# A change to a kernel

A Trainium2 kernel in raw Bass. Each change is traced through the code before it is run; then its result is given, and at the end why.

## The inputs

From the reference program:

~~~python
kernel_name = 'mk_rec_standalone_d1_rec_r8_f56a24'
_drawn_inputs = setup_inputs
def setup_inputs(seed: int=0):
    np.random.seed(seed)
    _w = jnp.asarray
    def _rec_inputs():
        import jax
        import jax.numpy as jnp
        _rk = jax.random.key(seed)
        r_users = jax.random.randint(jax.random.fold_in(_rk, 1), (1024,), 19, 49991, jnp.int32)
        return r_users
    r_users = _rec_inputs()
    def _L0_rec_setup():
        import jax, jax.numpy as jnp
        import numpy as np
        NUM_USERS = 6250
        NUM_ITEMS = 12500
        N_NODES = NUM_USERS + NUM_ITEMS
        NNZ = 250000
        LATENT = 64
        MINI = 16
        N_LAYERS = 3
        BATCH = 1024
        def _propagate(all_emb, rows, cols, vals):
            acc = all_emb
            x = all_emb
            for _ in range(N_LAYERS):
                x = jax.ops.segment_sum(vals[:, None] * x[cols], rows, num_segments=N_NODES)
                acc = acc + x
            return acc / (N_LAYERS + 1)
        def _upsample_nearest(x):
            idx = jnp.arange(LATENT) * MINI // LATENT
            return x[:, idx]
        key = jax.random.key(seed)
        ks = jax.random.split(key, 10)
        return {'emb_user': 0.1 * jax.random.normal(ks[0], (NUM_USERS, LATENT), jnp.float32), 'emb_item': 0.1 * jax.random.normal(ks[1], (NUM_ITEMS, LATENT), jnp.float32), 'bias_user': jnp.zeros((NUM_USERS, 1), jnp.float32), 'bias_item': jnp.zeros((NUM_ITEMS, 1), jnp.float32), 'mm_emb_user': 0.1 * jax.random.normal(ks[2], (NUM_USERS, MINI), jnp.float32), 'mm_emb_item': 0.1 * jax.random.normal(ks[3], (NUM_ITEMS, MINI), jnp.float32), 'graph_vals': jax.random.uniform(ks[4], (NNZ,), jnp.float32) / 32.0, 'users': jax.random.randint(ks[5], (BATCH,), 0, NUM_USERS, jnp.int32), 'graph_rows': jax.random.randint(ks[6], (NNZ,), 0, N_NODES, jnp.int32), 'graph_cols': jax.random.randint(ks[7], (NNZ,), 0, N_NODES, jnp.int32)}
    _L0_rec_all = _L0_rec_setup()
    _L0_rec_in = {k: v for k, v in _L0_rec_all.items() if k in ('emb_user', 'emb_item', 'bias_user', 'bias_item', 'mm_emb_user', 'mm_emb_item', 'graph_vals', 'graph_rows', 'graph_cols')}
    del _L0_rec_all
    return {'r_users': r_users, 'L0_rec_emb_user': _L0_rec_in['emb_user'], 'L0_rec_emb_item': _L0_rec_in['emb_item'], 'L0_rec_bias_user': _L0_rec_in['bias_user'], 'L0_rec_bias_item': _L0_rec_in['bias_item'], 'L0_rec_mm_emb_user': _L0_rec_in['mm_emb_user'], 'L0_rec_mm_emb_item': _L0_rec_in['mm_emb_item'], 'L0_rec_graph_vals': _L0_rec_in['graph_vals'], 'L0_rec_graph_rows': _L0_rec_in['graph_rows'], 'L0_rec_graph_cols': _L0_rec_in['graph_cols']}
def setup_inputs(seed=0):
    import zlib
    import numpy as np
    out = dict(_drawn_inputs(seed))
    spreads = {'L0_rec_bias_user': (0.0, 0.44), 'L0_rec_bias_item': (0.0, 0.1)}
    factors = {'L0_rec_emb_user': 8.0,
     'L0_rec_emb_item': 8.0,
     'L0_rec_mm_emb_user': 8.0,
     'L0_rec_mm_emb_item': 8.0,
     'L0_rec_graph_vals': 8.0}
    for name, (base, spread) in spreads.items():
        noise = np.random.default_rng([zlib.crc32(name.encode()), seed]).standard_normal(out[name].shape)
        drawn = base * np.exp(spread * noise) if base else spread * noise
        out[name] = jnp.asarray(drawn.astype(out[name].dtype))
    for name, factor in factors.items():
        out[name] = (out[name] * factor).astype(out[name].dtype)
    return out
~~~

## The kernel

This version passes the check below. Parts that the changes do not touch are left out, as marked.

~~~python
import itertools
from contextlib import ExitStack
import concourse.bass as bass
from concourse import mybir
FP32 = mybir.dt.float32
BF16 = mybir.dt.bfloat16
I32 = mybir.dt.int32
U16 = mybir.dt.uint16
U8 = mybir.dt.uint8
ALU = mybir.AluOpType
ACT = mybir.ActivationFunctionType
AX = mybir.AxisListType
P = 128
USERS, ITEMS, F, MINI = 6250, 12500, 64, 16
NODES = USERS + ITEMS
NNZ = 250000
BATCH = 1024
LAYERS = 3
TILES = -(-NODES // P)
LOG_N = 18
WIDE = (1 << LOG_N) // P
LOG_WIDE = LOG_N - 7
T = 1960
LAST_E = NNZ - (P - 1) * T
EVEN_P = (P - 1) // 16 * 16
FILL_ROW = 255 * P
LIFT = 24
SENTINEL = -float(1 << 100)
SUPERS = -(-TILES // 2)
BLOCK = 4
CHUNK = P * BLOCK
RUNS = TILES + 2
PAD = BLOCK - 1
PER_SUPER = PAD * (RUNS - 1) + CHUNK - 1
REAL = -(-(NNZ + SUPERS * PER_SUPER) // CHUNK)
DUMMIES = REAL * CHUNK - NNZ
EXTRA = DUMMIES - SUPERS * PER_SUPER
NEVER = 1.0e6
HALF = 64
ROWS_M = 3 * HALF
MWIDE = 16 * ROWS_M
CHUNKS_M = 4 * ROWS_M
SKIP = CHUNKS_M - REAL
CH0 = SKIP // 4 * 4
CHUNKS = CHUNKS_M - CH0
BODIES = CHUNKS // 16
REST = CHUNKS - BODIES * 16
HALVES = 2 * BODIES + 1
HALF_LOADS = [HALVES, HALVES - 1]
SENT_ROWS = [16 * (8 * BODIES + REST), 16 * 8 * BODIES]
DUOS = CHUNKS // 2
P0 = CH0 // 4
B_FIRST = (2 * HALF * 1024 - DUMMIES) // WIDE
B_EDGE = 2 * HALF * 1024 - DUMMIES - B_FIRST * WIDE
B_LEN = (HALF - B_FIRST) * WIDE
assert CH0 % 4 == 0 and REST == 4 and 0 < B_EDGE < WIDE
OFFSET = (SKIP - CH0) * P
RAISE = 1 << 17
SPARE = CHUNKS * P + 1
MARKS = SUPERS * (RUNS + 1)
MARK_COLS = -(-MARKS // P)
MARK_FIRST, ROW_FIRST, ROW_NEXT, DEST_AT = 10, 114, 119, 124
PIECE_P = [(P0, HALF, HALF + P0), (HALF, 2 * HALF, 0), (2 * HALF, ROWS_M, 2 * HALF)]
UB = 64
MOST_BLOCKS = (NNZ + SUPERS * (PAD * TILES + PAD)) // BLOCK
UNITS = -(-(MOST_BLOCKS + TILES * UB) // UB)
IU = 8
ITERS = -(-UNITS // IU)
ITERS += ITERS % 2
GOTS = 4
LOADS = [-(-(ITERS - g) // GOTS) for g in range(GOTS)]
UNITS = ITERS * IU
assert (ITERS - 2) % GOTS == 0
UCOLS = -(-UNITS // P)
POSTS = UNITS * UB
PARTS = 3
ROW = PARTS * BLOCK * F // 2 + BLOCK // 2
HROW = ROW // 2
assert POSTS % P == 0 and (POSTS // P) % 4 == 0
HG = 14
PAIRS = HG // 2
HIST = T // HG
assert HIST * HG == T and HIST % 2 == 0
VALUES = TILES + 1
PASSES = [(k, [j for j in range(k - 1, -1, -1) if j >= 7] if k > LOG_WIDE else [],
           [j for j in range(k - 1, -1, -1) if j < 7 or k <= LOG_WIDE]) for k in range(1, LOG_N + 1)]
PLACE_ONE = {9: 0, 10: 1, 0: 2, 1: 3, 2: 4, 3: 5, 4: 6, 5: 7, 6: 8, 7: 9, 8: 10}
PLACE_TWO = {16: 0, 17: 1, 11: 2, 12: 3, 13: 4, 14: 5, 15: 6, 9: 7, 10: 8, 7: 9, 8: 10}
STEPS, TURN = [], {}
# ... lines 90 to 95 left out
SORT_STEPS = len(STEPS)
TURNED = [sum(t <= n for t in TURN) for n in range(SORT_STEPS + 1)]
AT = [(n + TURNED[n]) % 2 for n in range(SORT_STEPS + 1)]
OWN_MASK = [t + 1 for t in TURN]
SUBS = [n - sum(m < n for m in OWN_MASK) for n in range(SORT_STEPS + 1)]
WITHIN = {2: 0, 3: 1, 4: 2, 5: 3, 6: 4, 7: 5, 8: 6, 0: 7, 1: 8}
UTILES = -(-USERS // P)
U_LANES = USERS - (UTILES - 1) * P
I_FIRST = UTILES * P - USERS
I_TILES = (NODES // P) - UTILES
I_LAST = NODES - (NODES // P) * P
SIDE = ITEMS // 2
SIDE_TILES = [(USERS + a * SIDE) // P for a in range(2)]
SIDE_LANES = [USERS + a * SIDE - t * P for a, t in enumerate(SIDE_TILES)]
SIDE_TURNS = SIDE_TILES[1] - SIDE_TILES[0] + 1
GROUPS = [(q, min(q + 4, SIDE_TURNS)) for q in range(0, SIDE_TURNS, 4)]
PIECES = [(0, 24), (24, SIDE_TURNS)]
TOT_DONE = 1 + 2 * len(PIECES)
assert SIDE_TILES[1] + SIDE_TURNS == TILES
SPLIT = 21
SPLITS = TILES // SPLIT
assert SPLITS * SPLIT == TILES
XT = PARTS * F
NB = 500
MT = BATCH // P
RATINGS = [(c, min(NB, SIDE - c)) for c in range(0, SIDE, NB)]
def build(nc, users, emb_u, emb_i, bias_u, bias_i, mm_u, mm_i, vals, rows, cols, out):
    lanes_d = nc.dram_tensor("lanes_d", [1, CHUNKS_M * CHUNK], BF16)
    dummies_d = nc.dram_tensor("dummies_d", [1, B_LEN], I32)
    marks_at = nc.dram_tensor("marks_at", [1, MARK_COLS * P], I32)
    marks_value = nc.dram_tensor("marks_value", [1, MARK_COLS * P], FP32)
    places = nc.dram_tensor("places", [SPARE + MARK_COLS * P, 1], FP32)
    lasts_d = nc.dram_tensor("lasts_d", [1, P], FP32)
    carry_d = nc.dram_tensor("carry_d", [1, P], FP32)
    dest_d = nc.dram_tensor("dest_d", [1, CHUNKS * P], I32)
    posts = nc.dram_tensor("posts", [POSTS + CHUNKS * P, ROW], FP32)
    unit_map = nc.dram_tensor("unit_map", [P, UCOLS], I32)
    user_rows = nc.dram_tensor("user_rows", [P * UTILES, F], FP32)
    out_v = out.rearrange("(p m) (a n) -> p m a n", m=MT, a=2)
    posts_flat = posts.rearrange("r w -> (r w)")
    with ExitStack() as ctx:
        def sb(name, shape, dt):
            return ctx.enter_context(nc.sbuf_tensor(name, shape, dt))
        def sem(name):
            return ctx.enter_context(nc.semaphore(name))
        store = sb("store", [P, (TILES + 1) * XT // 2], FP32)
        new = sb("new", [P, (TILES + IU - 1) * F], FP32)
        total = sb("total", [P, TILES * F], FP32)
        ring = sb("ring", [P, 10400], FP32)
        new3 = new[:, :].rearrange("p (t f) -> p t f", f=F)
        total3 = total[:, :].rearrange("p (t f) -> p t f", f=F)
        xparts = store[:, :].bitcast(BF16).rearrange("p (t x f) -> p t x f", x=PARTS, f=F)
# ... lines 148 to 152 left out
        rows_i = total[:, 0:T].bitcast(I32)
        cols_i = total[:, T:2 * T].bitcast(I32)
        hot_words = HG * (SUPERS + VALUES) // 2
        hots = [total[:, 2 * T + s * hot_words:2 * T + (s + 1) * hot_words].bitcast(BF16) for s in range(2)]
        col_b = total[:, 7028:7028 + T // 2].bitcast(BF16)
        row_b = total[:, 8008:8008 + T // 2].bitcast(BF16)
        mini = ring[:, 0:TILES * MINI].rearrange("p (t m) -> p t m", m=MINI)
        bits_a = ring[:, 2400:2400 + T].bitcast(I32)
        bits_b = ring[:, 4400:4400 + T].bitcast(I32)
        value_no = ring[:, 6400:6400 + VALUES].bitcast(BF16).rearrange("p (v c) -> p v c", c=2)
        nom_i = ring[0:SUPERS, 7500:7650].bitcast(I32)
        each_i = ring[0:SUPERS, 7660:7660 + PER_SUPER].bitcast(I32)
        run_i = ring[0:SUPERS, 8620:8620 + PAD * (RUNS - 1)].bitcast(I32)
        edge_f = ring[0:1, 9100:9100 + B_EDGE]
        edge_i = ring[0:1, 9800:9800 + EXTRA].bitcast(I32)
        def table(a, n, rows_=SUPERS):
            return total[0:rows_, a:a + n]
        W = RUNS + 1
# ... lines 171 to 259 left out
        psum = ctx.enter_context(nc.psum_tensor("psum", [P, 8, 512], FP32))
# ... lines 261 to 267 left out
        s_blank = sem("s_blank")
# ... lines 269 to 272 left out
        s_emb = sem("s_emb")
        s_mini = sem("s_mini")
        s_x0 = sem("s_x0")
# ... lines 276 to 357 left out
        def of_side(a, g):
            first, last = GROUPS[g]
            lo = max(first * P, SIDE_LANES[a])
            hi = min(last * P, SIDE_LANES[a] + SIDE)
            return lo - first * P, hi - first * P, lo - SIDE_LANES[a], hi - SIDE_LANES[a]
        def copy_side(engine_copy, a, g):
            lo, hi, to, end = of_side(a, g)
            rows_a = slice(a * F, (a + 1) * F)
            return engine_copy(items_t[rows_a, to:end], psum[rows_a, g % 4, lo:hi])
        def pair(of, bit, way):
            at = (PLACE_ONE if way == 1 else PLACE_TWO)[bit]
            v = of[:, 0:WIDE].rearrange("p (a w c) -> p a w c", w=2, c=1 << at)
            return [v[:, :, 0, :]], [v[:, :, 1, :]]
        def bank_of(of, b):
            return of[:, b * 512:(b + 1) * 512].rearrange("p (i q) -> p i q", q=4)
        def bank_turned(b, way):
            if way == "out":
                return psum[:, 4 + b, :].rearrange("p (i q) -> p i q", q=4)
            return psum[:, 4 + b, :].rearrange("p (q i) -> p i q", q=4)
        def bank_natural(bank):
            return bank.rearrange("p (q m z) -> p q z m", q=4, z=4)
        def merged(of, bit, way):
            if way == 2 and bit == 10:
                cuts = ((0, WIDE, WIDE // 2), (WIDE, MWIDE, HALF))
            elif way == 2:
                cuts = ((0, MWIDE, 512 if bit == 9 else 1 << (bit - LOG_WIDE)),)
            else:
                cuts = ((0, MWIDE, 1 << WITHIN[bit]),)
            views = [of[:, a:b].rearrange("p (a w c) -> p a w c", w=2, c=c) for a, b, c in cuts]
            return [v[:, :, 0, :] for v in views], [v[:, :, 1, :] for v in views]
        def group(of, g):
            if g == 2:
                return [of[:, WIDE:MWIDE].rearrange("p (k o s) -> p o k s", o=2, s=HALF)]
            return [of[:, 0:WIDE].rearrange("p (o k s) -> p o k s", o=2, s=P)[:, :, :, g * HALF:(g + 1) * HALF]]
        def by_row(of, p):
            if p == 2 * HALF:
                return of[:, WIDE:MWIDE].rearrange("p (k o s) -> p s o k", o=2, s=HALF)
            s, n = (HALF + P0, HALF - P0) if p == P0 else (0, HALF)
            return of[:, 0:WIDE].rearrange("p (o k s) -> p s o k", o=2, s=P)[:, s:s + n, :, :]
        MSTEPS_HIGH = [16, 15, 14, 13, 12, 11, 10, 9]
        MSTEPS_LOW = [8, 7, 6, 5, 4, 3, 2, 1, 0]
        TURNS = 2 * (LOG_N - LOG_WIDE)
        KEY_SORTED = SORT_STEPS + 4 * TURNS
        KEY_M1 = KEY_SORTED + 6
        KEY_HIGH = KEY_M1 + 2 + len(MSTEPS_HIGH)
        KEY_M2 = KEY_HIGH + 6
        KEY_LOW = KEY_M2 + len(MSTEPS_LOW)
        KEY_M3 = KEY_LOW + 6
        LOAD_HIGH = SORT_STEPS + 2 + len(MSTEPS_HIGH)
        LOAD_LOW = LOAD_HIGH + len(MSTEPS_LOW)
# ... lines 408 to 413 left out
        AT_SORTED = AT[SORT_STEPS]
        SUBS_SORTED = SUBS[SORT_STEPS] - SORT_STEPS - 2
        MASKS_SORTED = SUBS[SORT_STEPS]
        AT_M1 = 1 - AT_SORTED
        AT_HIGH = (AT_M1 + 1 + len(MSTEPS_HIGH)) % 2
        AT_M2 = 1 - AT_HIGH
        AT_LOW = (AT_M2 + len(MSTEPS_LOW)) % 2
        AT_M3 = 1 - AT_LOW
        MERGES = [(SORT_STEPS + 2 + q, j, 2, KEY_M1 + 2 + q, (AT_M1 + 1 + q) % 2) for q, j in enumerate(MSTEPS_HIGH)]
        MERGES += [(LOAD_HIGH + q, j, 1, KEY_M2 + q, (AT_M2 + q) % 2) for q, j in enumerate(MSTEPS_LOW)]
        AHEADS = SORT_STEPS + 1 + len(MSTEPS_HIGH) + len(MSTEPS_LOW)
        block = ctx.enter_context(nc.Block())
        @block.sync
        def _(sp):
            sp.wait_ge(s_blank, 1)
            for a, b in ((0, EVEN_P), (EVEN_P, P - 1)):
                sp.dma_start(rows_i[a:b, :], rows[a * T:b * T].rearrange("(p t) -> p t", t=T)).then_inc(s_rows, 16)
            sp.dma_start(rows_i[P - 1:P, 0:LAST_E], rows[(P - 1) * T:NNZ].rearrange("(p t) -> p t", p=1)).then_inc(s_rows, 16)
            sp.wait_ge(s_blank, 2)
            for a, b in ((0, EVEN_P), (EVEN_P, P - 1)):
                sp.dma_start(cols_i[a:b, :], cols[a * T:b * T].rearrange("(p t) -> p t", t=T)).then_inc(s_cols, 16)
            sp.dma_start(cols_i[P - 1:P, 0:LAST_E], cols[(P - 1) * T:NNZ].rearrange("(p t) -> p t", p=1)).then_inc(s_cols, 16)
            sp.wait_ge(s_blank, 4)
            for dst, ue, ie, s in ((new3, emb_u, emb_i, s_emb), (mini, mm_u, mm_i, s_mini)):
                sp.dma_start(dst[:, 0:UTILES - 1, :], ue[0:(UTILES - 1) * P, :].rearrange("(t p) f -> p t f", p=P)).then_inc(s, 16)
                sp.dma_start(dst[0:U_LANES, UTILES - 1, :], ue[(UTILES - 1) * P:USERS, :]).then_inc(s, 16)
                sp.dma_start(dst[U_LANES:P, UTILES - 1, :], ie[0:I_FIRST, :]).then_inc(s, 16)
                sp.dma_start(dst[:, UTILES:UTILES + I_TILES, :], ie[I_FIRST:I_FIRST + I_TILES * P, :].rearrange("(t p) f -> p t f", p=P)).then_inc(s, 16)
                sp.dma_start(dst[0:I_LAST, TILES - 1, :], ie[I_FIRST + I_TILES * P:ITEMS, :]).then_inc(s, 16)
            sp.wait_ge(s_blank, 5)
            sp.dma_start(places[0:CHUNKS * P, :].rearrange("(p c) o -> p (c o)", p=P), blank[:, 0:CHUNKS]).then_inc(s_noplaces, 16)
            per = POSTS // P // 4
            posts_v = posts[0:POSTS, :].rearrange("(p k r) w -> p k (r w)", p=P, r=4)
            for a, b in ((0, per // 4), (per // 4, per // 2), (per // 2, 3 * per // 4), (3 * per // 4, per)):
                sp.dma_start(posts_v[:, a:b, :], blank.rearrange("p (o w) -> p o w", o=1).broadcast_to([P, b - a, 4 * ROW])).then_inc(s_zeroed, 16)
            sp.wait_ge(s_uword, 1)
            sp.dma_start(unit_map[:, :], unit_word[:, :]).then_inc(s_umap, 16)
# ... lines 451 to 454 left out
            sp.dma_start(dummies_d[0:1, B_EDGE:B_EDGE + SUPERS * PER_SUPER].rearrange("o (c e) -> (o c) e", e=PER_SUPER), key_n).then_inc(s_dkout, 16)
            sp.dma_start(dummies_d[0:1, B_LEN - EXTRA:B_LEN], edge_i).then_inc(s_dkout, 16)
            sp.wait_ge(s_dkout, 48)
            halves = dummies_d.rearrange("o (p h e) -> (o p) h e", h=2, e=1024)
            for h in range(2):
                sp.dma_start(b_raw.bitcast(I32)[h * HALF + B_FIRST:(h + 1) * HALF, :], halves[:, h, :]).then_inc(s_bload, 16)
            sp.wait_ge(s_tabled, 1)
            sp.dma_start(marks_at[0:1, 0:MARKS].rearrange("o (s w) -> (o s) w", w=W), mark_at_i[:, :]).then_inc(s_tabout, 16)
            sp.dma_start(marks_value[0:1, 0:MARKS].rearrange("o (s w) -> (o s) w", w=W), mark_value).then_inc(s_tabout, 16)
            sp.dma_start(marks_at[0:1, MARKS:], spare_i[:, :]).then_inc(s_tabout, 16)
            sp.dma_start(marks_value[0:1, MARKS:], zeros[0:1, 0:MARK_COLS * P - MARKS]).then_inc(s_tabout, 16)
            sp.wait_ge(s_tabout, 64)
            sp.dma_start(spot_i[:, :], marks_at.rearrange("o (p k) -> (o p) k", p=P)).then_inc(s_tabin, 16)
# ... lines 468 to 493 left out
            for layer in range(LAYERS):
# ... lines 495 to 497 left out
                def lanes(i, h, n):
                    for b in range(n // 4):
                        sp.wait_ge(s_hots, i * 8 + (layer * DUOS + h * 4 + b * 2 + 2))
                        sp.sem_inc(s_sppace, 1)
                        sp.dma_start(idx[b], lanes_d[0:1, bass.ds(i * (16 * CHUNK) + (CH0 + h * 8 + b * 4) * CHUNK, 4 * CHUNK)].broadcast_to([P, 4 * CHUNK])).then_inc(s_idx[b], 16)
                with sp.Fori(0, BODIES) as i:
                    for h in range(2):
# ... lines 505 to 508 left out
                def load(i, g):
                    t = i * GOTS + (layer * ITERS + g)
                    sp.wait_ge(s_unit, t + 1)
                    sp.sem_inc(s_sppace, 1)
                    sp.dma_start(got[g], posts_flat[bass.ds(i * (GOTS * IU * UB * ROW) + g * IU * UB * ROW, IU * UB * ROW)].rearrange(
                        "(u p w) -> p u w", u=IU, w=HROW)).then_inc(s_got[g], 16)
# ... lines 515 to 519 left out
            bias_rows = bias_i.rearrange("(a o n) -> a o n", a=2, o=1)
            sp.dma_start(item_bias[0], bias_rows[0].broadcast_to([P, SIDE])).then_inc(s_bias[0], 16)
            sp.wait_ge(s_tot, 1)
            sp.dma_start(user_rows.rearrange("(p t) f -> p (t f)", p=P), user_sums).then_inc(s_urows, 16)
            sp.wait_ge(s_tot, TOT_DONE)
            sp.dma_start(item_bias[1], bias_rows[1].broadcast_to([P, SIDE])).then_inc(s_bias[1], 16)
            for j, (c, w) in enumerate(RATINGS):
                for m in range(MT):
# ... lines 528 to 532 left out
        def _(act):
            act.wait_ge(s_blank, 3)
            for a, b in ((0, EVEN_P), (EVEN_P, P - 1)):
                act.dma_start(vals_f[a:b, :], vals[a * T:b * T].rearrange("(p t) -> p t", t=T)).then_inc(s_vals, 16)
            act.dma_start(vals_f[P - 1:P, 0:LAST_E], vals[(P - 1) * T:NNZ].rearrange("(p t) -> p t", p=1)).then_inc(s_vals, 16)
            act.dma_start(who[:, :], users.rearrange("(p m) -> p m", m=MT)).then_inc(s_who, 16)
            def ahead(n):
                if n:
                    act.wait_ge(s_load, n)
                else:
                    act.wait_ge(s_vals, 48)
                    act.wait_ge(s_blank, 4)
                if TURNED[n]:
                    act.wait_ge(s_lturn, 4 * TURNED[n])
                nc.scalar.activation(loads[1 - AT[n]][:, 0:WIDE], loads[AT[n]][:, 0:WIDE], ACT.Copy).then_inc(s_ahead, 1)
            def mask_of(n):
                act.wait_ge(s_greater, SUBS[n] + 1)
                if n >= 2:
                    act.wait_ge(s_load, n - 1)
                nc.scalar.activation(masks[n % 2].bitcast(FP32), greater[SUBS[n] % 2], ACT.Relu).then_inc(s_mask, 1)
            def bring_keys(n):
                for b in range(2):
                    act.wait_ge(s_turned, 8 * (TURNED[n] - 1) + b + 1)
                    nc.scalar.activation(bank_of(keys[AT[n]], b), bank_turned(b, TURN[n]), ACT.Copy).then_inc(s_key, 1)
            def bring_loads(n):
                act.wait_ge(s_load, n)
                for b in range(4):
                    act.wait_ge(s_turned, 8 * (TURNED[n] - 1) + 4 + b + 1)
                    nc.scalar.activation(bank_of(loads[AT[n]], b), bank_turned(b, TURN[n]), ACT.Copy).then_inc(s_lturn, 1)
# ... lines 562 to 575 left out
            def ahead_m(n, at):
                act.wait_ge(s_load, n)
                nc.scalar.activation(loads[1 - at], loads[at], ACT.Copy).then_inc(s_ahead, 1)
# ... lines 579 to 581 left out
            def mask_m(n):
                act.wait_ge(s_greater, SUBS_SORTED + n + 1)
                act.wait_ge(s_load, n - 1)
                nc.scalar.activation(mmasks[n % 2].bitcast(FP32), greater_m[n % 2], ACT.Relu).then_inc(s_mask, 1)
# ... lines 586 to 599 left out
                    mask_m(LOAD_HIGH + n + 1)
            act.wait_ge(s_load, LOAD_LOW)
            for b in range(6):
                act.wait_ge(s_turned, TN_M3 + 6 + b + 1)
                nc.scalar.activation(loads[AT_M3][:, b * 512:(b + 1) * 512], psum[:, 6 + b % 2, :], ACT.Copy).then_inc(s_lturn, 1)
            act.wait_ge(s_decoded, 1)
            act.wait_ge(s_x0, 1)
            act.wait_ge(s_zeroed, 64)
            def cast_one(layer, q):
                a, b = q * SPLIT, (q + 1) * SPLIT
                nc.scalar.activation(xparts[:, a:b, 0, :], new3[:, a:b, :], ACT.Copy).then_inc(s_x1, 1)
            def cast_two(layer, q):
                a, b = q * SPLIT, (q + 1) * SPLIT
                act.wait_ge(s_xr, layer * SPLITS + q + 1)
                nc.scalar.activation(xparts[:, a:b, 1, :], rest[q % 2], ACT.Copy).then_inc(s_x2, 1)
# ... lines 615 to 623 left out
                def refill(i, h, first, n):
                    if layer or not first:
                        act.wait_ge(s_scat[h], i * 128 + layer * SENT_ROWS[h])
                    at = bass.ds(i * 16 + h * 8, n)
                    nc.scalar.activation(dring[:, h, 0:n], dest_m[:, at], ACT.Copy)
                    nc.scalar.activation(msg_lanes[:, h * 16:h * 16 + 2 * n, :], lanes_m[:, at, :].rearrange("p s (a e) -> p (s a) e", e=2), ACT.Copy)
                def take_apart(i, first, pairs=8):
                    for d in range(pairs):
                        s = d % 2
                        if d % 4 == 0:
                            refill(i, d // 4, first, min(8, 2 * pairs - 2 * d))
                        act.wait_ge(s_scaled, i * 8 + (layer * DUOS + d + 5))
                        nc.scalar.activation(msg_parts[:, 0, 4 * d:4 * d + 4, :], scaled_high[s], ACT.Copy).then_inc(s_high, 1)
                        for k, scale in enumerate((2.0 ** -15, 2.0 ** -23)):
                            last = nc.scalar.activation(digits[s][:, k, :], scaled_byte[s][k], ACT.Copy, scale=scale)
                        last.then_inc(s_digits, 1)
# ... lines 640 to 644 left out
                def copy_lanes(i, g):
                    act.wait_ge(s_got[g], i * 16 + (layer * LOADS[g] + 1) * 16)
                    nc.scalar.activation(lanes_c[g], lanes_t[g], ACT.Copy).then_inc(s_laned, 1)
# ... lines 648 to 652 left out
            for g in range(len(GROUPS)):
                act.wait_ge(s_turns, g + 1)
                copy_side(lambda to, of: nc.scalar.activation(to, of, ACT.Copy), 0, g).then_inc(s_side[0], 1)
            act.wait_ge(s_uemb, 16 * MT)
            nc.scalar.activation(ustage, who_emb.rearrange("p m (o f) -> p m o f", o=1).broadcast_to([P, MT, 2, F]),
# ... lines 658 to 665 left out
        def _(pool):
            pool.iota(iota_i[:, :], pattern=[[1, RUNS]], base=0, channel_multiplier=0).then_inc(s_const, 1)
            pool.iota(lane_i[:, :], pattern=[[1, 1]], base=0, channel_multiplier=1).then_inc(s_const, 1)
            pool.iota(unit_no[:, :], pattern=[[1, UCOLS]], base=0, channel_multiplier=UCOLS).then_inc(s_const, 1)
            pool.iota(nom_i[:, 0:RUNS], pattern=[[PAD, RUNS]], base=0, channel_multiplier=PER_SUPER).then_inc(s_const, 1)
            pool.iota(nom_i[:, RUNS:RUNS + 1], pattern=[[1, 1]], base=PER_SUPER, channel_multiplier=PER_SUPER).then_inc(s_const, 1)
            pool.iota(each_i, pattern=[[1, PER_SUPER]], base=0, channel_multiplier=PER_SUPER).then_inc(s_const, 1)
            pool.iota(run_i.rearrange("p (r e) -> p r e", e=PAD), pattern=[[1, RUNS - 1], [0, PAD]], base=256 * (1 + LIFT),
                      channel_multiplier=256).then_inc(s_const, 1)
            pool.memset(edge_f, SENTINEL).then_inc(s_const, 1)
            pool.memset(blank, 0.0).then_inc(s_const, 1)
            def greater_of(n):
                k, j, way = STEPS[n]
                low, high = pair(keys[AT[n]], j, way)
                if n:
                    pool.wait_ge(s_key, n + 4 * TURNED[n])
                if j == k - 1 and k <= LOG_WIDE:
                    pool.wait_ge(s_flipped, k)
                if SUBS[n] >= 2:
                    pool.wait_ge(s_mask, SUBS[n] - 1)
                nc.gpsimd.tensor_tensor(greater[SUBS[n] % 2].rearrange("p (a c) -> p a c", c=low[0].shape[2]), low[0], high[0],
                                        ALU.subtract).then_inc(s_greater, 1)
            for n in range(SORT_STEPS):
                if n not in OWN_MASK:
                    greater_of(n)
                if n == MARK_FIRST - 1:
                    pool.iota(order_i, pattern=[[1, CHUNKS]], base=-OFFSET - RAISE, channel_multiplier=CHUNKS).then_inc(s_orders, 1)
                    pool.wait_ge(s_noplaces, 16)
                    pool.wait_ge(s_tabin, 32)
                k = n - MARK_FIRST
                if 0 <= k < MARK_COLS:
                    pool.indirect_dma_start(
                        out=places[:, :], out_offset=bass.IndirectOffsetOnAxis(ap=spot_i[:, k:k + 1], axis=0),
                        in_=spot_v[:, k:k + 1], in_offset=None).then_inc(s_placed, 16)
            for n, j, way, keyed, at in MERGES:
                low, high = merged(keys[at], j, way)
                pool.wait_ge(s_key, keyed)
                pool.wait_ge(s_mask, n - 2 - SORT_STEPS + MASKS_SORTED + 1)
                done = 0
                for a, b in zip(low, high):
# ... lines 706 to 708 left out
                last.then_inc(s_greater, 1)
            pool.wait_ge(s_zeroed, 64)
            for layer in range(LAYERS):
                done = layer * CHUNKS
                def scatter(i, chunks):
                    for n in range(chunks):
                        h, c = n // 8, n % 8
                        if n % 2 == 0:
                            pool.wait_ge(s_msg, i * 8 + (layer * DUOS + n // 2 + 1))
                        pool.sem_inc(s_pace, 1)
                        pool.indirect_dma_start(
                            out=posts[:, :], out_offset=bass.IndirectOffsetOnAxis(ap=dring[:, h, c:c + 1], axis=0),
                            in_=msg[:, n, :], in_offset=None).then_inc(s_scat[h], 16)
                with pool.Fori(0, BODIES) as i:
                    scatter(i, 16)
                scatter(BODIES, REST)
                pool.wait_ge(s_taken, (layer + 1) * SPLITS)
                pool.memset(new[:, :], 0.0).then_inc(s_clean, 1)
            pool.wait_ge(s_whoidx, 1)
            for m in range(MT):
                pool.indirect_dma_start(
                    out=who_bias[:, m:m + 1], out_offset=None, in_=bias_u[:, :],
                    in_offset=bass.IndirectOffsetOnAxis(ap=who_i[:, 0, m:m + 1], axis=0)).then_inc(s_whobias, 16)
            pool.wait_ge(s_urows, 16)
            for m in range(MT):
                pool.indirect_dma_start(
# ... lines 735 to 737 left out
        def _(dve):
            chain = [0]
            def link(ins):
                chain[0] += 1
                ins.then_inc(s_dve, 1)
                dve.wait_ge(s_dve, chain[0])
            nc.vector.memset(rows_i[96:P, LAST_E:T], FILL_ROW).then_inc(s_blank, 1)
            nc.vector.memset(cols_i[96:P, LAST_E:T], 0).then_inc(s_blank, 1)
            nc.vector.memset(loads[0][:, T:WIDE], 0.0)
            nc.vector.memset(loads[0][96:P, LAST_E:T], 0.0).then_inc(s_blank, 1)
            nc.vector.memset(new3[:, TILES - 1, :], 0.0)
            nc.vector.memset(mini[:, TILES - 1, :], 0.0).then_inc(s_blank, 1)
            nc.vector.memset(zeros[:, :], 0.0)
            nc.vector.memset(nothing[:, :], 0.0)
            nc.vector.memset(xparts[:, TILES, :, :], 0.0)
            nc.vector.memset(edge_i, ((SUPERS + LIFT) << 23) | ((RUNS - 1) << 15))
            link(nc.vector.memset(ones_f[:, :], 1.0))
            dve.wait_ge(s_const, 9)
            dve.sem_inc(s_blank, 1)
            nc.vector.tensor_copy(lane_f[:, 0:1], lane_i[:, :])
            nc.vector.tensor_copy(iota_r[:, :], iota_i[:, :])
            nc.vector.tensor_copy(iota_l[:, :], iota_i[:, 0:P])
            nc.vector.tensor_copy(value_no[:, :, :], iota_i[:, 0:VALUES].rearrange("p (v o) -> p v o", o=1).broadcast_to([P, VALUES, 2]))
            nc.vector.tensor_scalar(place_i[:, 0:1], lane_i[:, :], 2, None, ALU.logical_shift_right)
            link(nc.vector.tensor_scalar(place_i[:, 1:2], lane_i[:, :], 3, 5, ALU.bitwise_and, ALU.logical_shift_left))
# ... lines 763 to 788 left out
            def hot_group(i, s, first):
                if not first:
                    dve.wait_ge(s_hotused, i * 2 + (s - 1))
                of = [b[:, bass.ds(i * (2 * HG) + s * HG, HG)].rearrange("p (g o c) -> p g o c", o=1, c=2) for b in (col_b, row_b)]
                split = SUPERS * HG
                for x, a, n in ((0, 0, SUPERS), (1, split, VALUES)):
                    last = nc.vector.tensor_tensor(hots[s][:, a:a + n * HG].rearrange("p (g v c) -> p g v c", g=PAIRS, c=2),
                                                   of[x].broadcast_to([P, PAIRS, n, 2]),
                                                   value_no[:, 0:n, :].rearrange("p (o v) c -> p o v c", o=1).broadcast_to([P, PAIRS, n, 2]),
                                                   ALU.is_equal)
                last.then_inc(s_hot, 1)
# ... lines 800 to 811 left out
            link(nc.vector.tensor_tensor(real, real, bits_b, ALU.bitwise_or))
            nc.vector.tensor_scalar(bits_b, bits_a, 7, 15, ALU.logical_shift_right, ALU.logical_shift_left)
            link(nc.vector.tensor_scalar(bits_a, bits_a, P - 1, None, ALU.bitwise_and))
            link(nc.vector.tensor_tensor(bits_a, bits_a, bits_b, ALU.bitwise_or))
            link(nc.vector.tensor_tensor(real, real, bits_a, ALU.bitwise_or))
            nc.vector.memset(keys[0][:, T:WIDE], SENTINEL)
            dve.wait_ge(s_emb, 16 * 5)
            dve.wait_ge(s_mini, 16 * 5)
            new4 = new[:, 0:TILES * F].rearrange("p (t r) -> p t r", r=F // MINI)
            small = mini.rearrange("p t (f o) -> p (t f) o", o=1)
            nc.vector.tensor_tensor(new4, new4, small.broadcast_to([P, TILES * MINI, F // MINI]), ALU.add).then_inc(s_x0, 1)
            dve.wait_ge(s_hotused, HIST)
            link(nc.vector.memset(incl, 0.0))
            nc.vector.memset(cum, 0.0)
            link(nc.vector.tensor_tensor_scan(incl[:, 0:TILES], joint, zeros[0:SUPERS, 0:TILES], 0.0, ALU.add, ALU.add))
            nc.vector.tensor_copy(cum[:, 2:TILES + 2], incl[:, 0:TILES])
            nc.vector.tensor_copy(cum[:, RUNS:W], incl[:, TILES - 1:TILES])
            nc.vector.tensor_copy(nom, nom_i)
            nc.vector.tensor_copy(run_f[:, 0:PAD * (RUNS - 1)], run_i)
            link(nc.vector.tensor_copy(each, each_i))
            dve.sem_inc(s_sums, 1)
            dve.wait_ge(s_above, 1)
            link(nc.vector.tensor_scalar(cum, cum, above, None, ALU.add))
# ... lines 835 to 845 left out
            nc.vector.tensor_tensor(key_f[:, 0:body].rearrange("p (r e) -> p r e", e=PAD),
                                    taken[:, 1:RUNS].rearrange("p (r o) -> p r o", o=1).broadcast_to([SUPERS, RUNS - 1, PAD]),
                                    each[:, 0:body].rearrange("p (r e) -> p r e", e=PAD), ALU.is_le)
            link(nc.vector.tensor_scalar(key_f[:, body:], each[:, body:], taken[:, RUNS:W], float(256 - (RUNS - 1)), ALU.is_ge, ALU.mult))
            nc.vector.tensor_tensor(key_f[:, 0:body], key_f[:, 0:body], run_f[:, 0:body], ALU.add)
            link(nc.vector.tensor_scalar(key_f[:, body:], key_f[:, body:], edges[0:SUPERS, 0:1], None, ALU.add))
            link(nc.vector.tensor_copy(key_n, key_f))
            nc.vector.tensor_scalar(key_n, key_n, 15, None, ALU.logical_shift_left).then_inc(s_dkeys, 1)
            dve.wait_ge(s_x0, 1)
            nc.vector.memset(b_raw, SENTINEL).then_inc(s_dkeys, 1)
            dve.wait_ge(s_perrow, 1)
            link(nc.vector.tensor_scalar(units_i, per_tile, float(UB - 1), None, ALU.add))
            link(nc.vector.tensor_scalar(units_i, units_i, UB.bit_length() - 1, None, ALU.logical_shift_right))
            link(nc.vector.tensor_scalar(units, units_i, 1.0, None, ALU.max))
            link(nc.vector.tensor_tensor_scan(upto, units, zeros[:, 0:TILES], 0.0, ALU.add, ALU.add))
# ... lines 861 to 880 left out
            nc.vector.tensor_scalar(unit_word[:, :], unit_tile[:, :], float(TILES - 1), float(F),
                                    ALU.min, ALU.mult).then_inc(s_uword, 1)
            dve.wait_ge(s_who, 16)
            link(nc.vector.tensor_copy(who_f[:, 0, :], who[:, :]))
# ... lines 885 to 928 left out
            def short_runs(v):
                if len(v.shape) > 3 or v.shape[2] < 512:
                    return v
                if v.shape[1] > 1:
                    return v.rearrange("p a (x c) -> p x a c", c=256)
                return v.rearrange("p a (y x c) -> p x (a y) c", y=2, c=256)
            def follow(aheads, low_v, high_v, low_vto, high_vto, mask):
                dve.wait_ge(s_ahead, aheads)
                for v, to, m in zip(high_v, low_vto, mask):
                    nc.vector.copy_predicated(short_runs(to), short_runs(m), short_runs(v))
                for v, to, m in zip(low_v, high_vto, mask):
                    last = nc.vector.copy_predicated(short_runs(to), short_runs(m), short_runs(v))
                last.then_inc(s_load, 1)
            def mask_at(n):
                return masks[n % 2].rearrange("p (a c) -> p a c", c=pair(keys[0], *STEPS[n][1:])[0][0].shape[2])
# ... lines 944 to 956 left out
            def move_values(n):
# ... lines 958 to 972 left out
                else:
                    m = m.rearrange("p a (o c) -> p a o c", o=1).broadcast_to([P, WIDE // 2 // c, 2, c])
                nc.vector.copy_predicated(to, m, of).then_inc(s_load, 1)
            def bring(n):
                dve.wait_ge(s_greater, SUBS[n])
# ... lines 978 to 988 left out
            def fill_rows():
                dve.wait_ge(s_marked, 16)
                nc.vector.memset(row_in[:, 0:1], float(POSTS + OFFSET + RAISE))
                link(nc.vector.tensor_scalar(bare, marked, 0.0, None, ALU.is_equal))
                nc.vector.tensor_tensor_scan(filled, bare, marked, 0.0, ALU.mult, ALU.add).then_inc(s_row, 1)
            def fill_firsts():
                dve.wait_ge(s_rowin, 16)
                link(nc.vector.tensor_scalar(row_bare, row_in, 0.0, None, ALU.is_equal))
                nc.vector.tensor_tensor_scan(row_out, row_bare, row_in, 0.0, ALU.mult, ALU.add).then_inc(s_row, 1)
            def destinations():
                dve.wait_ge(s_rowin, 32)
                dve.wait_ge(s_orders, 1)
                link(nc.vector.tensor_scalar(bare, filled, 0.0, None, ALU.is_equal))
                link(nc.vector.scalar_tensor_tensor(filled, bare, carry, filled, ALU.mult, ALU.add))
                nc.vector.tensor_tensor(dest_i, filled, order_i, ALU.add).then_inc(s_row, 1)
# ... lines 1004 to 1029 left out
            for b in range(6):
                dve.wait_ge(s_turned, TN_M1 + b + 1)
                of, to = psum[:, 6 + b % 2, :], keys[AT_M1][:, b * 512:(b + 1) * 512]
                if b < 4:
                    of, to = bank_natural(of), to.rearrange("p (q z m) -> p q z m", q=4, z=4)
                nc.vector.tensor_scalar(to, of, -1.0 if b < 4 else 1.0, None, ALU.mult).then_inc(s_key, 1)
            a, b = AT_M1, 1 - AT_M1
            n = SORT_STEPS
# ... lines 1038 to 1049 left out
            def merge_keys(n, j, way, keyed, at):
                low, high = merged(keys[at], j, way)
                low_to, high_to = merged(keys[1 - at], j, way)
                dve.wait_ge(s_key, keyed)
                dve.wait_ge(s_greater, SUBS_SORTED + n)
                for a, b, to in zip(low, high, low_to):
                    nc.vector.tensor_tensor(to, a, b, ALU.min)
                for a, b, to in zip(low, high, high_to):
                    last = nc.vector.tensor_tensor(to, a, b, ALU.max)
                last.then_inc(s_key, 1)
            def merge_loads(n, j, way, keyed, at):
                low = merged(keys[at], j, way)[0]
                at_m = itertools.accumulate([0] + [v.shape[1] * v.shape[2] for v in low])
                mask = [mmasks[n % 2][:, a:a + v.shape[1] * v.shape[2]].rearrange("p (a c) -> p a c", c=v.shape[2])
                        for a, v in zip(at_m, low)]
                dve.wait_ge(s_mask, n - SORT_STEPS + MASKS_SORTED + 1)
                follow(n, *merged(loads[at], j, way), *merged(loads[1 - at], j, way), mask)
            def merges(steps):
                for q, step in enumerate(steps):
                    merge_keys(*step)
                    if q:
                        merge_loads(*steps[q - 1])
                merge_loads(*steps[-1])
                dve.wait_ge(s_greater, SUBS_SORTED + steps[-1][0] + 1)
# ... lines 1074 to 1112 left out
            nc.vector.tensor_tensor(slot_off[:, :].rearrange("o (i u) -> o i u", u=IU), offs,
                                    offs[:, :, 0:1].broadcast_to([1, P * UCOLS // IU, IU]), ALU.subtract).then_inc(s_slots, 1)
            dve.wait_ge(s_slots, 1)
            def keep_rest(layer, q):
                a, b = q * SPLIT, (q + 1) * SPLIT
                dve.wait_ge(s_x1, layer * SPLITS + q + 1)
                if q >= 2:
                    dve.wait_ge(s_x3, layer * SPLITS + q - 1)
                nc.vector.tensor_tensor(rest[q % 2], new3[:, a:b, :], xparts[:, a:b, 0, :], ALU.subtract).then_inc(s_xr, 1)
            def take(layer, q):
                a, b = q * SPLIT, (q + 1) * SPLIT
                if layer == 0:
                    nc.vector.tensor_copy(total3[:, a:b, :], new3[:, a:b, :]).then_inc(s_taken, 1)
                else:
                    nc.vector.tensor_tensor(total3[:, a:b, :], total3[:, a:b, :], new3[:, a:b, :], ALU.add).then_inc(s_taken, 1)
            def third_part(layer, q):
                a, b = q * SPLIT, (q + 1) * SPLIT
                dve.wait_ge(s_x2, layer * SPLITS + q + 1)
                dve.wait_ge(s_xr, layer * SPLITS + q + 1)
                nc.vector.tensor_tensor(xparts[:, a:b, 2, :], rest[q % 2], xparts[:, a:b, 1, :], ALU.subtract).then_inc(s_x3, 1)
            for layer in range(LAYERS):
# ... lines 1134 to 1142 left out
                def scale(i, d, at):
                    by_edge = "p (e f) -> p e f"
                    nc.vector.tensor_tensor(scaled[d % 2].rearrange(by_edge, f=F), psum[:, d % 4, :].rearrange(by_edge, f=F),
                                            vals_m[:, bass.ds(i * 16 + 2 * at, 2), :].rearrange("p c b -> p (c b)").rearrange("p (e o) -> p e o", o=1).broadcast_to([P, 8, F]),
                                            ALU.mult).then_inc(s_scaled, 1)
                def low_parts(i, d, at):
                    g = layer * DUOS + at + 1
                    s, q = d % 2, slice(4 * d, 4 * d + 4)
                    dve.wait_ge(s_high, i * 8 + g)
                    nc.vector.tensor_scalar(power[s].bitcast(U16).rearrange("p (q w) -> p q w", q=4), msg_parts[:, 0, q, :].bitcast(U16), 0xFF80, None,
                                            ALU.bitwise_and).then_inc(s_power, 1)
                    dve.wait_ge(s_power, i * 8 + g)
                    dve.wait_ge(s_digits, i * 8 + g)
                    nc.vector.tensor_tensor(msg_parts[:, 1:PARTS, q, :], digits[s].rearrange("p k (q w) -> p k q w", q=4),
                                            power[s].rearrange("p (o q w) -> p o q w", o=1, q=4).broadcast_to([P, 2, 4, 2 * F]),
                                            ALU.mult).then_inc(s_msg, 1)
# ... lines 1159 to 1186 left out
                def prepare(i, s, at_g):
                    it = layer * ITERS + s
                    dve.wait_ge(s_laned, i * 2 + (it + 1))
                    for q in range(2):
                        nc.vector.tensor_tensor(spread[s % 2][:, 4 * q:4 * q + 4, :, :],
                                                lanes_c[at_g][:, 4 * q:4 * q + 4, :].rearrange("p u (o e) -> p u o e", o=1).broadcast_to([P, 4, P, 2]),
                                                wide_lane[:, :, :].rearrange("p (o l) e -> p o l e", o=1).broadcast_to([P, 4, P, 2]),
                                                ALU.is_equal).then_inc(s_spread, 1)
                def add(i, s, at_t):
                    it = layer * ITERS + s
                    dve.wait_ge(s_unit, i * 2 + (it + GOTS + 1))
                    dve.wait_ge(s_add, i * 2 + (it + 2))
                    tiles = new[:, bass.ds(at_t, IU * F)]
                    nc.vector.tensor_tensor(tiles, tiles, psum[:, s % 2, :], ALU.add).then_inc(s_add, 1)
                def tiles_at(first, n):
                    return nc.values_load_multi_w_load_instructions(
                        first_off[0:1, bass.ds(first, n)], engines=(mybir.EngineType.DVE,), min_val=0,
                        max_val=(TILES - 1) * F, skip_runtime_bounds_check_because="the chip clamps each to (TILES - 1) * F above")[1]
# ... lines 1205 to 1214 left out
            dve.wait_ge(s_add, LAYERS * ITERS + 2)
            nc.vector.tensor_tensor(user_sums, total[:, 0:UTILES * F], new[:, 0:UTILES * F], ALU.add).then_inc(s_tot, 1)
            for p, e in PIECES:
                for a in range(2):
                    tiles = slice(SIDE_TILES[a] + p, SIDE_TILES[a] + e)
                    nc.vector.tensor_tensor(sides[:, p:e, a, :], total3[:, tiles, :], new3[:, tiles, :], ALU.add).then_inc(s_tot, 1)
            for g in range(len(GROUPS)):
                dve.wait_ge(s_turns, g + 1)
# ... lines 1223 to 1261 left out
                def columns_of(side, b, q):
                    if TURN[n] == "out":
                        return side[:, b * 512:(b + 1) * 512].rearrange("p (i q) -> p q i", q=4)[:, q, :]
                    return side[:, (4 * b + q) * P:(4 * b + q + 1) * P]
# ... lines 1266 to 1280 left out
            def room(b, key_from, keyed, load_from):
                if b >= 2:
                    if b - 2 < keyed:
                        pe.wait_ge(s_key, key_from + b - 1)
                    else:
                        pe.wait_ge(s_lturn, load_from + b - 2 - keyed + 1)
            def flat_turn(of, b, q):
                n = 4 * b + q
                return of[:, n * P:(n + 1) * P]
            def sorted_turn(of, b, q):
                return of[:, 0:WIDE].rearrange("p (l r) -> p r l", r=16)[:, b + 4 * q, :]
# ... lines 1292 to 1332 left out
                def supers(i, n):
                    return nc.values_load_multi_w_load_instructions(
                        super_d[0:1, bass.ds(i * 16 + n, 4)], engines=(mybir.EngineType.PE,), min_val=0,
                        max_val=(SUPERS - 1) * 2 * PARTS, skip_runtime_bounds_check_because="the chip clamps each above")[1]
# ... lines 1337 to 1404 left out
_INS = ["r_users", "L0_rec_emb_user", "L0_rec_emb_item", "L0_rec_bias_user", "L0_rec_bias_item",
        "L0_rec_mm_emb_user", "L0_rec_mm_emb_item", "L0_rec_graph_vals", "L0_rec_graph_rows",
        "L0_rec_graph_cols"]
def kernel(**inputs):
# ... lines 1409 to 1414 left out
    for name in _INS:
# ... lines 1416 to 1419 left out
        args.append(nc.dram_tensor(name, a.shape, _mybir.dt.from_np(a.dtype), kind="ExternalInput").ap())
    args.append(nc.dram_tensor("out", (BATCH, ITEMS), _mybir.dt.float32, kind="ExternalOutput").ap())
# ... lines 1422 to 1425 left out
~~~

## The check

Each version is built for the chip and then run in the instruction-level simulator with its race detector on. The run must end, and the outputs must be finite and agree with the reference within bounds. A version can fail by a data race, a semaphore race, a deadlock, NaN or inf, wrong values, a read of memory that it has not written, or a refusal by the build. The simulator fills memory that was never written with NaN and refuses most reads of bytes that still belong to an earlier tile.

## Change 1, to the kernel above

~~~diff
--- before.py
+++ after.py
@@ -59,6 +59,8 @@
 SPARE = CHUNKS * P + 1
 MARKS = SUPERS * (RUNS + 1)
 MARK_COLS = -(-MARKS // P)
+SMALL, SMALL_FIRST = 6, 128
+SMALLS = -(-(TILES - 1) // SMALL)
 MARK_FIRST, ROW_FIRST, ROW_NEXT, DEST_AT = 10, 114, 119, 124
 PIECE_P = [(P0, HALF, HALF + P0), (HALF, 2 * HALF, 0), (2 * HALF, ROWS_M, 2 * HALF)]
 UB = 64
@@ -156,7 +158,7 @@
         hots = [total[:, 2 * T + s * hot_words:2 * T + (s + 1) * hot_words].bitcast(BF16) for s in range(2)]
         col_b = total[:, 7028:7028 + T // 2].bitcast(BF16)
         row_b = total[:, 8008:8008 + T // 2].bitcast(BF16)
-        mini = ring[:, 0:TILES * MINI].rearrange("p (t m) -> p t m", m=MINI)
+        mini = ring[:, 7048:7048 + TILES * MINI].rearrange("p (t m) -> p t m", m=MINI)
         bits_a = ring[:, 2400:2400 + T].bitcast(I32)
         bits_b = ring[:, 4400:4400 + T].bitcast(I32)
         value_no = ring[:, 6400:6400 + VALUES].bitcast(BF16).rearrange("p (v c) -> p v c", c=2)
@@ -434,12 +436,13 @@
                 sp.dma_start(cols_i[a:b, :], cols[a * T:b * T].rearrange("(p t) -> p t", t=T)).then_inc(s_cols, 16)
             sp.dma_start(cols_i[P - 1:P, 0:LAST_E], cols[(P - 1) * T:NNZ].rearrange("(p t) -> p t", p=1)).then_inc(s_cols, 16)
             sp.wait_ge(s_blank, 4)
-            for dst, ue, ie, s in ((new3, emb_u, emb_i, s_emb), (mini, mm_u, mm_i, s_mini)):
+            def rows_of(dst, ue, ie, s):
                 sp.dma_start(dst[:, 0:UTILES - 1, :], ue[0:(UTILES - 1) * P, :].rearrange("(t p) f -> p t f", p=P)).then_inc(s, 16)
                 sp.dma_start(dst[0:U_LANES, UTILES - 1, :], ue[(UTILES - 1) * P:USERS, :]).then_inc(s, 16)
                 sp.dma_start(dst[U_LANES:P, UTILES - 1, :], ie[0:I_FIRST, :]).then_inc(s, 16)
                 sp.dma_start(dst[:, UTILES:UTILES + I_TILES, :], ie[I_FIRST:I_FIRST + I_TILES * P, :].rearrange("(t p) f -> p t f", p=P)).then_inc(s, 16)
                 sp.dma_start(dst[0:I_LAST, TILES - 1, :], ie[I_FIRST + I_TILES * P:ITEMS, :]).then_inc(s, 16)
+            rows_of(new3, emb_u, emb_i, s_emb)
             sp.wait_ge(s_blank, 5)
             sp.dma_start(places[0:CHUNKS * P, :].rearrange("(p c) o -> p (c o)", p=P), blank[:, 0:CHUNKS]).then_inc(s_noplaces, 16)
             per = POSTS // P // 4
@@ -458,6 +461,7 @@
             halves = dummies_d.rearrange("o (p h e) -> (o p) h e", h=2, e=1024)
             for h in range(2):
                 sp.dma_start(b_raw.bitcast(I32)[h * HALF + B_FIRST:(h + 1) * HALF, :], halves[:, h, :]).then_inc(s_bload, 16)
+            rows_of(mini, mm_u, mm_i, s_mini)
             sp.wait_ge(s_tabled, 1)
             sp.dma_start(marks_at[0:1, 0:MARKS].rearrange("o (s w) -> (o s) w", w=W), mark_at_i[:, :]).then_inc(s_tabout, 16)
             sp.dma_start(marks_value[0:1, 0:MARKS].rearrange("o (s w) -> (o s) w", w=W), mark_value).then_inc(s_tabout, 16)
@@ -603,7 +607,7 @@
                 act.wait_ge(s_turned, TN_M3 + 6 + b + 1)
                 nc.scalar.activation(loads[AT_M3][:, b * 512:(b + 1) * 512], psum[:, 6 + b % 2, :], ACT.Copy).then_inc(s_lturn, 1)
             act.wait_ge(s_decoded, 1)
-            act.wait_ge(s_x0, 1)
+            act.wait_ge(s_x0, SMALLS + 1)
             act.wait_ge(s_zeroed, 64)
             def cast_one(layer, q):
                 a, b = q * SPLIT, (q + 1) * SPLIT
@@ -685,9 +689,22 @@
                     pool.wait_ge(s_mask, SUBS[n] - 1)
                 nc.gpsimd.tensor_tensor(greater[SUBS[n] % 2].rearrange("p (a c) -> p a c", c=low[0].shape[2]), low[0], high[0],
                                         ALU.subtract).then_inc(s_greater, 1)
+            def small_added(p):
+                rows_p = P
+                tiles = slice(p * SMALL, min((p + 1) * SMALL, TILES - 1))
+                if p == 0:
+                    pool.wait_ge(s_emb, 16 * 5)
+                    pool.wait_ge(s_mini, 16 * 5)
+                if p == SMALLS:
+                    rows_p, tiles = I_LAST, slice(TILES - 1, TILES)
+                to = new3[0:rows_p, tiles, :].rearrange("p t (m r) -> p (t m) r", r=F // MINI)
+                of = mini[0:rows_p, tiles, :].rearrange("p t (m o) -> p (t m) o", o=1)
+                nc.gpsimd.tensor_tensor(to, to, of.broadcast_to(list(to.shape)), ALU.add).then_inc(s_x0, 1)
             for n in range(SORT_STEPS):
                 if n not in OWN_MASK:
                     greater_of(n)
+                if 0 <= n - SMALL_FIRST <= SMALLS:
+                    small_added(n - SMALL_FIRST)
                 if n == MARK_FIRST - 1:
                     pool.iota(order_i, pattern=[[1, CHUNKS]], base=-OFFSET - RAISE, channel_multiplier=CHUNKS).then_inc(s_orders, 1)
                     pool.wait_ge(s_noplaces, 16)
@@ -746,7 +763,7 @@
             nc.vector.memset(loads[0][:, T:WIDE], 0.0)
             nc.vector.memset(loads[0][96:P, LAST_E:T], 0.0).then_inc(s_blank, 1)
             nc.vector.memset(new3[:, TILES - 1, :], 0.0)
-            nc.vector.memset(mini[:, TILES - 1, :], 0.0).then_inc(s_blank, 1)
+            dve.sem_inc(s_blank, 1)
             nc.vector.memset(zeros[:, :], 0.0)
             nc.vector.memset(nothing[:, :], 0.0)
             nc.vector.memset(xparts[:, TILES, :, :], 0.0)
@@ -815,11 +832,6 @@
             link(nc.vector.tensor_tensor(bits_a, bits_a, bits_b, ALU.bitwise_or))
             link(nc.vector.tensor_tensor(real, real, bits_a, ALU.bitwise_or))
             nc.vector.memset(keys[0][:, T:WIDE], SENTINEL)
-            dve.wait_ge(s_emb, 16 * 5)
-            dve.wait_ge(s_mini, 16 * 5)
-            new4 = new[:, 0:TILES * F].rearrange("p (t r) -> p t r", r=F // MINI)
-            small = mini.rearrange("p t (f o) -> p (t f) o", o=1)
-            nc.vector.tensor_tensor(new4, new4, small.broadcast_to([P, TILES * MINI, F // MINI]), ALU.add).then_inc(s_x0, 1)
             dve.wait_ge(s_hotused, HIST)
             link(nc.vector.memset(incl, 0.0))
             nc.vector.memset(cum, 0.0)
@@ -851,7 +863,6 @@
             link(nc.vector.tensor_scalar(key_f[:, body:], key_f[:, body:], edges[0:SUPERS, 0:1], None, ALU.add))
             link(nc.vector.tensor_copy(key_n, key_f))
             nc.vector.tensor_scalar(key_n, key_n, 15, None, ALU.logical_shift_left).then_inc(s_dkeys, 1)
-            dve.wait_ge(s_x0, 1)
             nc.vector.memset(b_raw, SENTINEL).then_inc(s_dkeys, 1)
             dve.wait_ge(s_perrow, 1)
             link(nc.vector.tensor_scalar(units_i, per_tile, float(UB - 1), None, ALU.add))
~~~

### Trace

1. The diff, hunk by hunk.
 - Constants: `SMALL, SMALL_FIRST = 6, 128`, and `SMALLS`.
 - `mini` moves from ring columns 0.. to 7048...
 - SP: the embedding loop becomes `rows_of`. It is called for `new3` at the old place and for `mini` after the two `s_bload` DMAs.
 - ACT: `s_x0` threshold 1 becomes `SMALLS + 1`.
 - Pool: `small_added(p)` adds `mini` into `new3` at sort steps from 128, each call incrementing `s_x0`.
 - DVE: the `mini` memset that carried `s_blank` is replaced by `dve.sem_inc(s_blank, 1)`.
 - DVE: the large add with its `s_emb` and `s_mini` waits is removed.
 - DVE: the `s_x0` wait before the `b_raw` memset is removed.

2. Numbers. TILES = ceil(18750/128) = 147 and I_LAST = 18750 - 146*128 = 62. SMALLS = ceil(146/6) = 25, so p runs 0..25 at n = 128..153 and gives 26 increments. ACT waits for 26. PASSES holds 171 compare steps. STEPS is filled in lines left out, but ROW and DEST constants reach 124. Nothing printed puts n = 153 past the end of the sort.

3. Slices of `small_added`. For p = 0, tiles are 0..5: `to` is [128, 96, 4] and `of` broadcasts [128, 96, 1]. For p = 12, tiles are 72..77. For p = 24, the slice is 144..min(150, 146), two tiles. For p = 25, rows are 62 and the tile is 146. Together they cover every real row once. All operands are FP32 in SBUF, legal for this engine.

4. Does the dropped `mini` memset expose unwritten bytes? The last DMA of `rows_of` writes `dst[0:I_LAST, TILES - 1, :]`, and the p = 25 add reads only those 62 rows. Rows 62..127 of `new3` tile 146 keep the DVE zero. This closes.

5. Does the moved `mini` land on live data? It spans 7048 to 7048 + 2352 = 9400. With SUPERS = 74, RUNS = 149 and PER_SUPER = 3*148 + 511 = 955, that covers `nom_i` (7500..7650), `each_i` (7660..8615), `run_i` (8620..9064) and the start of `edge_f` (9100..). The iotas finish before `s_const` reaches 9. DVE copies `nom_i`, `run_i` and `each_i` before it produces `key_n`. SP issues the mini loads after `sp.wait_ge(s_dkout, 48)`, so the key DMAs have completed. The edge DMA and the `s_dkeys` wait fall in lines left out, but 48 is three DMAs, of which two are printed. Other ring tenants at 7048..9400 during the sort are not shown.

6. Could Pool wait forever at n = 128? At n = 9, Pool already needs `s_tabin` 32, and SP issues the table DMAs after `rows_of(mini, ...)` on the same queue. The mini loads have therefore been issued long before n = 128 and need nothing from the later steps. This closes on the n = 9 wait.

7. Consumers of the sum. ACT waits `s_x0` for 26 before `cast_one`. `keep_rest` on DVE waits `s_x1`, which follows the cast. Pool's own memset of `new` comes after `s_taken`. The removed `s_x0` wait ahead of the `b_raw` memset protected the old location of `mini`. The location of `b_raw` is not printed, but the new `mini` loads follow the `s_bload` issues. Nothing printed breaks here.

8. Now the `s_blank` replacement. Before, the DVE sequence was
 `nc.vector.memset(new3[:, TILES - 1, :], 0.0)`
 `nc.vector.memset(mini[:, TILES - 1, :], 0.0).then_inc(s_blank, 1)`
 The increment rode on a completing engine instruction behind the `new3` memset in a FIFO engine. After, the `new3` memset has no increment and `dve.sem_inc(s_blank, 1)` follows it. No `link` and no wait stands between them.

9. Is a bare increment a completion signal? The Trainium skill's PSUM page separates engine instructions from sequencer-only ones. The sequencer only waits for earlier instructions to be dispatched, and an increment on a trailing nop may fire while they are still in flight. `sem_inc` is a semaphore operation of the sequencer kind. The other two printed DVE uses, `dve.sem_inc(s_blank, 1)` after `s_const` and `dve.sem_inc(s_sums, 1)`, each come after a `link`, which waits on the preceding instruction's completion. This one does not.

10. The values by hand. The intended order is rows memset to 1, cols memset to 2, second loads memset to 3, `sem_inc` to 4. DVE can dispatch these memsets (five in all with `new3`; its queue is 8 deep) and execute `sem_inc` while the first runs. Then `s_blank` becomes 1 from the bare increment, and `sp.wait_ge(s_blank, 1)` is met with the rows memset unfinished. After that, 2 means only the rows memset, and ACT's wait for 3 can pass with the loads memset pending. So one threshold can be met by different increments.

11. The memory consequence. The rows DMA for partitions 0..111 writes columns 0..1959, while `memset(rows_i[96:P, LAST_E:T], FILL_ROW)` covers partitions 96..111 of the tail. If the wait passes early, the two writes are unordered. At value 4, even with the earlier memsets done, the `new3` tile 146 memset may still be running. SP then writes `new3[0:62, 146, :]` by DMA, another unordered pair. No later line orders either.

12. Weighing. The slices, thresholds, engine legality and deadlock question close; some ring tenancy is unseen. The fault is the bare increment on `s_blank`. It mixes with completion increments of the same semaphore, which makes SP's very first wait ambiguous, and it loses the `new3` memset's completion. The ambiguous wait is met before the `new3` DMA, so a semaphore race is the likeliest first report, with a data race on `rows_i` or `new3` next. A pass would require `sem_inc` to act in order with DVE completions.

Verdict before the run: it fails with a semaphore race (chance of passing: 17 in 100).

### Result

The version failed with a semaphore race.

~~~text
SemaphoreRace: SP (I-53) waits for semaphore $101 s_blank >= 1, which can be met by DVE (I-3882) (incremented it to 1) and also by DVE (I-3887) (incremented it to 4): on hardware the wait may pass after either.
~~~

## Trying a fix

Steps 8 to 10 found this fault. SP's `s_blank >= 1` should be met by the increment on the rows memset (I-3882, to 1). The bare `dve.sem_inc(s_blank, 1)` (I-3887, to 4) can meet it too. The fourth increment must ride on the `new3` memset.

~~~diff
--- before.py
+++ after.py
@@ -763,6 +763,5 @@
             nc.vector.memset(loads[0][:, T:WIDE], 0.0)
             nc.vector.memset(loads[0][96:P, LAST_E:T], 0.0).then_inc(s_blank, 1)
-            nc.vector.memset(new3[:, TILES - 1, :], 0.0)
-            dve.sem_inc(s_blank, 1)
+            nc.vector.memset(new3[:, TILES - 1, :], 0.0).then_inc(s_blank, 1)
             nc.vector.memset(zeros[:, :], 0.0)
             nc.vector.memset(nothing[:, :], 0.0)
~~~

The fourth increment now comes at completion of the `new3` memset, behind the rows, cols and loads memsets, so the thresholds 1 to 4 keep their meaning and the embedding DMA follows the zeroing. The count is unchanged. The other `dve.sem_inc(s_blank, 1)` stands after a `link`. What remains is a hidden fault: an unprinted tenant of ring columns 7048 to 9400, or of the place where `b_raw` lies. The printed orders around both close, so a pass is likely. Chance of passing: 85 in 100.

The patched version passed the check.

The run confirms that the race on `s_blank` is gone; the patched version was not run on a chip. The patch cures the fault and gives up no part of the change. The cause says the increment "must ride on the `new3` memset", but `link` around that memset before `dve.sem_inc` would also do. The forecast guessed at the unprinted place of `b_raw`; the check raised nothing there.

## Why change 1 failed

The Trainium skill's PSUM page gives the rule: a sequencer instruction such as a nop waits only for earlier instructions to be dispatched, so its increment, with no wait or drain before it, is no completion signal, while one attached to an engine instruction fires when that instruction completes. Before the change the `mini` memset carried the fourth increment, and VectorE's strict FIFO put its completion behind the memsets ahead of it.

A chip could be harmed by that rule (not run): `FILL_ROW` writes could land over rows already loaded by DMA on partitions 96 to 126, columns 1080 to 1959, and the zeros over loaded rows of `new3`.

The trace in hindsight. The verdict before the run was right. Steps 8 to 10 decided it, and they hold. Recounted: TILES 147, SMALLS 25, 26 increments of `s_x0`, five memsets ahead of `sem_inc`, EVEN_P 112, LAST_E 1080.

Step 7 guessed that the removed wait "protected the old location of `mini`", since the place of `b_raw` is not printed. Steps 2 and 5 also touched left-out lines and said so. The patched version keeps the moved `mini` and the Pool adds, which settles those doubts for this check. The data race of step 11 has the same cause and is absent there.

To carry over. When an instruction that carried a semaphore increment is removed, check that the replacement increment rides on an engine instruction, or on or behind a drain, or follows a wait for completion. A bare `sem_inc` behind unfinished memsets can overtake their increments on the same semaphore.
